# A change to a kernel

A Trainium2 kernel in raw Bass. Each change is traced through the code before it is run; then its result is given, and at the end why.

## The inputs

From the reference program:

~~~python
kernel_name = 'mk_cond_seq_d1_seqx_r4_7ba63e'
_drawn_inputs = setup_inputs
def setup_inputs(seed: int=0):
    np.random.seed(seed)
    _w = jnp.asarray
    def _rec_inputs():
        import jax
        import jax.numpy as jnp
        _rk = jax.random.key(seed)
        x = -0.0003482 + 1 * jax.random.normal(jax.random.fold_in(_rk, 1), (32, 256, 288), jnp.float32)
        _lenS = 256 - jax.random.randint(jax.random.fold_in(_rk, 7), (32,), 0, max(1, 256 // 4) + 1, jnp.int32)
        _lenS2 = 256 - jax.random.randint(jax.random.fold_in(_rk, 8), (32,), 0, max(1, 256 // 4) + 1, jnp.int32)
        cond_1152 = 0.00257642 + 1.0011 * jax.random.normal(jax.random.fold_in(_rk, 11), (32, 288), jnp.float32)
        return (x, cond_1152)
    x, cond_1152 = _rec_inputs()
    def _L0_cond_setup():
        import jax, jax.numpy as jnp
        import numpy as np
        from jax.scipy.linalg import expm
        N, D, COND_DIM = (288, 64, 288)
        B, T = (16, 256)
        def _rotation(cond, W, b):
            v = jax.nn.silu(cond) @ W.T + b
            iu, ju = jnp.triu_indices(D, k=1)
            A = jnp.zeros((cond.shape[0], D, D), dtype=v.dtype)
            A = A.at[:, iu, ju].set(v).at[:, ju, iu].set(-v)
            return expm(A)
        key = jax.random.key(seed)
        k1, k2, k3, k4, k5 = jax.random.split(key, 5)
        x = jax.random.normal(k1, (B, T, N), dtype=jnp.float32)
        cond = jax.random.normal(k2, (B, COND_DIM), dtype=jnp.float32)
        P = jax.random.normal(k3, (N, D), dtype=jnp.float32)
        n_skew = D * (D - 1) // 2
        bound = 1.0 / np.sqrt(COND_DIM)
        W = jax.random.uniform(k4, (n_skew, COND_DIM), minval=-bound, maxval=bound, dtype=jnp.float32)
        b = jax.random.uniform(k5, (n_skew,), minval=-bound, maxval=bound, dtype=jnp.float32)
        return {'x': x, 'cond': cond, 'P': P, 'W': W, 'b': b}
    _L0_cond_all = _L0_cond_setup()
    _L0_cond_in = {k: v for k, v in _L0_cond_all.items() if k in ('P', 'W', 'b')}
    del _L0_cond_all
    return {'x': x, 'cond_1152': cond_1152, 'L0_cond_P': _L0_cond_in['P'], 'L0_cond_W': _L0_cond_in['W'], 'L0_cond_b': _L0_cond_in['b']}
def setup_inputs(seed=0):
    import zlib
    import numpy as np
    out = dict(_drawn_inputs(seed))
    spreads = {}
    factors = {}
    for name, (base, spread) in spreads.items():
        noise = np.random.default_rng([zlib.crc32(name.encode()), seed]).standard_normal(out[name].shape)
        drawn = base * np.exp(spread * noise) if base else spread * noise
        out[name] = jnp.asarray(drawn.astype(out[name].dtype))
    for name, factor in factors.items():
        out[name] = (out[name] * factor).astype(out[name].dtype)
    return out
~~~

## The kernel

This version passes the check below. Parts that the changes do not touch are left out, as marked.

~~~python
from contextlib import ExitStack
import concourse.bass as bass
from concourse import mybir
F32 = mybir.dt.float32
F32R = mybir.dt.float32r
BF16 = mybir.dt.bfloat16
I32 = mybir.dt.int32
ALU = mybir.AluOpType
ACT = mybir.ActivationFunctionType
AX = mybir.AxisListType
NB = 32
T = 256
N = 288
D = 64
NC = 3
KC = N // NC
GB = 2
NG = NB // GB
BT = GB * T
NQ = NB // 2
PG = 4
NPG = NQ // PG
Q = 32
# ... lines 24 to 30 stand in the diff
NEWTON = 6
SWEEPS = 12
GENERAL_NEWTON = 24
NEWTON_TOL = 1e-4
SIGN_MARGIN = 256.0
C2, C3, C4, C5, C6 = 0.0416666571657677, 0.00138887393400706, 2.479333172713527e-05, 2.734932968796656e-07, 1.8413557053625046e-09
S1, S2, S3, S4, S5 = 0.166666591359001, 0.008333188068671657, 0.00019832099913381806, 2.7302947877662567e-06, 2.1809401449776777e-08
def rotation_kernel(nc, xb, cond, pc, pt, wd, bd, out):
    with ExitStack() as ctx:
        def sb(name, shape, dt=F32):
            return ctx.enter_context(nc.sbuf_tensor(name, shape, dt))
        def sem(name):
            return ctx.enter_context(nc.semaphore(name))
        x = sb("x", [KC, NG, NC, BT])
        def at_room(*tensors):
            with ExitStack() as room:
                return [room.enter_context(nc.sbuf_tensor(name, shape, dt)) for name, shape, dt in tensors]
        wq, xs = at_room(("wq", [KC + 1, NC, NV, BANK], F32), ("xs", [KC, 2, NC, 2, BT], F32R))
        pair = [128, NQ, 2, D]
# ... lines 50 to 55 stand in the diff
            ("fh", [128, NB, 2, D], F32R), ("em", [128, NQ, D], F32), ("tmp", [KC, 2, BT], F32),
            ("fl", [128, NB, 2, D], F32R), ("ys", [128, 2, 2, BT], F32R))
        room = sb("room", [128, 12288])
        y = sb("y", [128, NG, BT])
        pcs = sb("pcs", [KC, NC, D])
        phl = sb("phl", [KC, NC, 2, D], F32R)
        pts = sb("pts", [D, N])
        cnd = sb("cnd", [KC, NC, NB])
        cexp = sb("cexp", [KC, NC, NB])
        silu = sb("silu", [KC + 1, NC, NB])
        ident = sb("ident", [128, 128])
        neg3 = sb("neg3", [D, D])
        pos2 = sb("pos2", [D, D])
        phi = sb("phi", [D, D])
        su = sb("su", [D, D])
        suh = sb("suh", [D, D])
        colm = sb("colm", [D, 2 * D])
# ... lines 73 to 80 stand in the diff
        tm = sb("tm", [D, D])
        mm = sb("mm", [D, 2 * D])
        junk = sb("junk", [D, 2 * D])
        small = sb("small", [D, 8])
        qq = sb("qq", [D, 2 * D])
        qh = sb("qh", [D, 1])
# ... lines 87 to 97 left out
        inact = sb("inact", [D, D])
        sg = sb("sg", [128, 1])
        xd = sb("xd", [D, 2, D])
        bdx = sb("bdx", [128, 128])
        uuh = sb("uuh", [128, N], F32R)
        uul = sb("uul", [128, N], F32R)
# ... lines 104 to 110 stand in the diff
        bdb = sb("bdb", [128, NQ, 128])
        (vtri,) = at_room(("vtri", [128, 1024], F32))
        tri3, tri4 = (vtri[:, k * 512:(k + 1) * 512].rearrange("p (q j) -> p q j", q=NQ) for k in range(2))
        wst = sb("wst", [128, 2, BT], F32R)
        ps = [ctx.enter_context(nc.psum_tensor(f"ps{i}", [128, 512], F32)) for i in range(8)]
        pq = ps[0:2]
        py = ps[2:4]
        pe_ = ps[4:8]
        out_banks = (pe_[0], pq[0], pq[1]), (pe_[1], pe_[2], pe_[3])
        p_in, pt_in, c_in = sem("p_in"), sem("pt_in"), sem("c_in")
        w_in = [sem(f"w_in{i}") for i in range(4)]
        b_in = sem("b_in")
        x_in = [sem("x_in0"), sem("x_in1")]
        masks = sem("masks")
        idle_ones = sem("idle_ones")
        pool_chain = sem("pool_chain")
        ones_row = sem("ones_row")
        exp_done, silu_done = sem("exp_done"), sem("silu_done")
        dv = sem("dv")
        g_ps, gdiag, groot = sem("g_ps"), sem("gdiag"), sem("groot")
        qr_mm, qr_sb = sem("qr_mm"), sem("qr_sb")
        xs_used, y_sb = sem("xs_used"), sem("y_sb")
# ... lines 133 to 141 stand in the diff
        ex_act, ex_dve, ex_pool = sem("ex_act"), sem("ex_dve"), sem("ex_pool")
        gen_mm, gen_sb, gen_dv = sem("gen_mm"), sem("gen_sb"), sem("gen_dv")
        xtra_mm, xtra_sb = sem("xtra_mm"), sem("xtra_sb")
        final = sem("final")
        uu_mm, uu_sb = sem("uu_mm"), sem("uu_sb")
        em_sb, f_mm, f_hi, f_lo = sem("em_sb"), sem("f_mm"), sem("f_hi"), sem("f_lo")
        y_hi, y_lo_dve, y_lo_pool = sem("y_hi"), sem("y_lo_dve"), sem("y_lo_pool")
        w_mm, w_hi, w_lo = sem("w_mm"), sem("w_hi"), sem("w_lo")
        o_mm, o_dve, o_act, o_pool = sem("o_mm"), sem("o_dve"), sem("o_act"), sem("o_pool")
        stored = sem("stored")
        block = ctx.enter_context(nc.Block())
        @block.sync
        def _(sp):
# ... lines 155 to 159 left out
            sp.dma_start(wq[KC:KC + 1, 0, :, :], bd).then_inc(b_in, 16)
            for k in range(4):
# ... lines 162 to 165 left out
                sp.dma_start(wq[0:KC, :, k, :], wd[:, :, k, :]).then_inc(w_in[k], 16)
# ... lines 167 to 175 left out
            sp.wait_ge(stored, 16 * NG)
        @block.gpsimd
        def _(pool):
            n = [0]
            def link(ins):
                n[0] += 1
                ins.then_inc(pool_chain, 1)
                pool.wait_ge(pool_chain, n[0])
            link(nc.gpsimd.memset(mm[:, D:2 * D], 0.0))
            nc.gpsimd.memset(idle[:, :], 1.0).then_inc(idle_ones, 1)
# ... lines 186 to 206 stand in the diff
                                                 base=0, pattern=[[sign, Q]], channel_multiplier=-sign))
# ... lines 208 to 233 stand in the diff
                    pool.wait_ge(ex_dve, lv * NPG + (3 * NPG + g + 1))
                    nc.gpsimd.tensor_tensor(bdb[0:D, qs, 0:D], sc[0:D, qs, 1, :],
                                            onesm[0:D, 0:D].rearrange("p (a d) -> p a d", a=1).to_broadcast([D, PG, D]),
                                            ALU.mult).then_inc(ex_pool, 1)
            def y_low_odd(g):
                pool.wait_ge(y_hi, g + 1)
                nc.gpsimd.tensor_tensor(ys[:, 1, 1, :], y[:, g, :], ys[:, 1, 0, :].bitcast(F32), ALU.subtract).then_inc(y_lo_pool, 1)
            y_low_odd(1)
            for k in range(NG):
                if k % 2 == 0 and k + 3 < NG:
                    y_low_odd(k + 3)
                pool.wait_ge(o_act, k + 1)
                nc.gpsimd.tensor_tensor(x[:, k, 2, :], x[:, k, 2, :], tmp[:, k % 2, :], ALU.add).then_inc(o_pool, 1)
        def f_twice(k):
            return pe_[k][:, :].rearrange("p (b a d) -> p b a d", b=8, a=1).to_broadcast([128, 8, 2, D])
        @block.scalar
        def _(act):
            act.wait_ge(c_in, 16)
            nc.scalar.activation(cexp[:, :, :], cnd[:, :, :], ACT.Exp, scale=-1.0).then_inc(exp_done, 1)
            act.wait_ge(gdiag, 1)
            nc.scalar.activation(small[:, 1:2], small[:, 0:1], ACT.Sqrt).then_inc(groot, 1)
            act.wait_ge(p_in, 16)
            nc.scalar.activation(phl[:, :, 0, :], pcs[:, :, :], ACT.Copy).then_inc(p_hi, 1)
            for r in range(2):
# ... lines 258 to 264 stand in the diff
                        act.wait_ge(xs_used, h * 6 + (3 * r + c + 1))
                        nc.scalar.activation(xs[:, r, c, 0, :], x[:, bass.ds(h * 2 + (2 + r), 1), c, :].rearrange("p a t -> p (a t)"),
                                             ACT.Copy).then_inc(x_hi, 1)
                    nc.scalar.activation(y[:, bass.ds(h * 2 + r, 1), :].rearrange("p a t -> p (a t)"),
# ... lines 269 to 306 stand in the diff
                nc.scalar.activation(bdb[D:128, qs, D:128], sc[D:128, qs, 1, :], ACT.Copy).then_inc(ex_act, 1)
            with act.Fori(0, LEVELS) as lv:
                for g in range(NPG):
                    qs = slice(g * PG, (g + 1) * PG)
                    pg = pe_[g][:, :].rearrange("p (q k d) -> p q k d", q=PG, k=2)
                    act.wait_ge(ex_dve, lv * NPG + (4 * NPG + g + 1))
                    nc.scalar.activation(bdb[D:128, qs, D:128], sc[D:128, qs, 1, :], ACT.Copy)
                    nc.scalar.activation(sc[:, qs, 0, :], pg[:, :, 1, :], ACT.Copy, scale=4.0).then_inc(ex_act, 1)
            def y_high(g):
                if g >= 2:
                    act.wait_ge(w_mm, g - 1)
                nc.scalar.activation(ys[:, g % 2, 0, :], y[:, g, :], ACT.Copy).then_inc(y_hi, 1)
            act.wait_ge(em_sb, 2)
            y_high(0)
            def f_high(k):
                act.wait_ge(f_mm, k + 1)
                nc.scalar.activation(fh[:, k * 8:(k + 1) * 8, :, :], f_twice(k), ACT.Copy).then_inc(f_hi, 1)
# ... lines 324 to 359 left out
        def newton_pe(pe, mmsem, sbsem, k, filler=None):
            f = filler or (lambda: None)
            pe.wait_ge(sbsem, k)
            nc.tensor.matmul(pq[0][:, 0:D], gs[:, :], xx[:, 0:D], start=True, stop=True).then_inc(mmsem, 1)
            nc.tensor.matmul(pq[1][:, 0:D], ident[0:D, :], neg3[:, :], start=True, stop=False)
            f()
            pe.wait_ge(sbsem, k + 1)
            nc.tensor.matmul(pq[1][:, 0:D], xx[:, :], tm[:, :], start=False, stop=True).then_inc(mmsem, 1)
            f()
            pe.wait_ge(sbsem, k + 2)
            nc.tensor.matmul(pq[0][:, D:2 * D], mm[:, :], xx[:, D:2 * D], start=True, stop=True)
            nc.tensor.matmul(pq[0][0:D, 0:D], xx[:, D:2 * D], mm[:, 0:D], start=True, stop=True).then_inc(mmsem, 1)
            f()
# ... lines 373 to 387 left out
        def x_low(v, g, r):
            v.wait_ge(x_hi, g * 3 + 3)
            src = x[:, g, 2, :] if isinstance(g, int) else x[:, bass.ds(g, 1), 2, :].rearrange("p a t -> p (a t)")
            nc.vector.tensor_tensor(xs[:, r, 2, 1, :], src, xs[:, r, 2, 0, :].bitcast(F32), ALU.subtract).then_inc(x_lo_dve, 1)
        SWEEP_DV = 5
        def sweep_dve(v, mmsem, k, sbsem, dvsem, base, dst):
            v.wait_ge(mmsem, k)
            nc.vector.tensor_tensor_reduce(out=junk[:, 0:D], in0=pq[0][0:D, 0:D], in1=ident[0:D, 0:D],
                                           scale=-0.5, scalar=qh[:, 0:1], op0=ALU.mult, op1=ALU.add,
# ... lines 397 to 412 left out
        def general_dve(v):
            for h in range(2):
                last = nc.vector.tensor_scalar(xx[:, h * D:(h + 1) * D], ident[0:D, 0:D], small[:, 2:3], None, ALU.mult)
# ... lines 416 to 425 left out
            base = D * (GENERAL_NEWTON + 3)
# ... lines 427 to 437 left out
        def _(v):
            count = [0]
            def out_(ins):
                ins.then_inc(dv, 1)
                count[0] += 1
                return count[0]
            def start_x():
                for h in range(2):
                    last = nc.vector.tensor_scalar(xx[:, h * D:(h + 1) * D], ident[0:D, 0:D], small[:, 2:3], None, ALU.mult)
                return last
            v.wait_ge(masks, 1)
            v.wait_ge(g_ps, 1)
            nc.vector.tensor_tensor_reduce(out=junk[:, 0:D], in0=pq[0][0:D, 0:D], in1=ident[0:D, 0:D],
                                           scale=1.0, scalar=0.0, op0=ALU.mult, op1=ALU.add,
                                           accum_out=small[:, 0:1]).then_inc(gdiag, 1)
            for h in range(2):
                nc.vector.tensor_copy(gs[:, h * D:(h + 1) * D], pq[0][0:D, 0:D])
            v.wait_ge(groot, 1)
            v.wait_ge(dv, out_(nc.vector.reciprocal(small[:, 2:3], small[:, 1:2])))
            start_x().then_inc(qr_sb, 1)
            v.wait_ge(p_hi, 1)
            nc.vector.tensor_tensor(phl[:, :, 1, :], pcs[:, :, :], phl[:, :, 0, :].bitcast(F32), ALU.subtract).then_inc(p_lo, 1)
            v.wait_ge(exp_done, 1)
# ... lines 461 to 503 stand in the diff
                if NEWTON + i < NG:
                    x_low(v, NEWTON + i, i % 2)
                if i in behind:
                    behind[i]()
# ... lines 508 to 546 stand in the diff
                for h in range(2):
                    hs = slice(h * D, (h + 1) * D)
                    nc.vector.tensor_copy(bdz2[hs, qs, hs], zz[hs, qs, 0, :])
                for k, ratio in ((0, C6 / C5), (1, S5 / S4)):
# ... lines 551 to 558 stand in the diff
                qs = slice(g * PG, (g + 1) * PG)
                pg = pe_[g][:, :].rearrange("p (q k d) -> p q k d", q=PG, k=2)
# ... lines 561 to 574 stand in the diff
                v.wait_ge(ex_mm, 3 * NPG + g + 1)
                for k, factor in ((0, -2 * C3), (1, S2)):
# ... lines 577 to 582 stand in the diff
            v.wait_ge(dv, out_(nc.vector.tensor_scalar(st1[0:1, 4:5], st1[0:1, 3:4], 0.0, None, ALU.is_le)))
            v.wait_ge(dv, out_(nc.vector.scalar_tensor_tensor(out=st1[0:1, 5:6], in0=st1[0:1, 0:1], scalar=NEWTON_TOL,
                                                              in1=st1[0:1, 4:5], op0=ALU.is_le, op1=ALU.mult)))
            nc.vector.tensor_scalar(redo_qr[0:1, 0:1], st1[0:1, 5:6], -1.0, 1.0, ALU.mult, ALU.add).then_inc(flags, 1)
            v.wait_ge(flags, 1)
            v.wait_ge(more_sb, 1)
            deeper = v.value_load(more[0:1, 0:1], min_val=0, max_val=1)
            redo = v.value_load(redo_qr[0:1, 0:1], min_val=0, max_val=1)
            with v.If(redo):
                general_dve(v)
            for h in range(2):
                last = nc.vector.tensor_copy(xd[:, h, :], xx[:, 0:D])
            last.then_inc(final, 1)
            nc.vector.tensor_scalar(sg[0:D, :], uh[:, :], 0.0, -2.0, ALU.is_ge, ALU.mult).then_inc(final, 1)
            nc.vector.tensor_scalar(sg[D:128, :], uh[:, :], 0.0, -2.0, ALU.is_ge, ALU.mult).then_inc(final, 1)
            v.wait_ge(final, 3)
            nc.vector.tensor_scalar(sg[:, :], sg[:, :], 1.0, None, ALU.add).then_inc(final, 1)
            v.wait_ge(final, 4)
            for h in range(2):
# ... lines 602 to 619 stand in the diff
            with v.If(deeper):
                with v.Fori(0, EXTRA) as lv:
                    for g in range(NPG):
                        qs = slice(g * PG, (g + 1) * PG)
                        pg = pe_[g][:, :].rearrange("p (q k d) -> p q k d", q=PG, k=2)
                        v.wait_ge(xtra_mm, lv * NPG + (g + 1))
                        nc.vector.scalar_tensor_tensor(out=sc[:, qs, 1, :], in0=sc[:, qs, 1, :], scalar=2.0, in1=pg[:, :, 0, :],
                                                       op0=ALU.mult, op1=ALU.add).then_inc(xtra_sb, 1)
                        nc.vector.tensor_scalar(sc[:, qs, 0, :], pg[:, :, 1, :], 4.0, None, ALU.mult)
                        v.wait_ge(xtra_sb, lv * (2 * NPG) + (2 * g + 1))
                        for h in range(2):
                            hs = slice(h * D, (h + 1) * D)
                            last = nc.vector.tensor_copy(bdb[hs, qs, hs], sc[hs, qs, 1, :])
                        last.then_inc(xtra_sb, 1)
                v.wait_ge(xtra_sb, 2 * NPG * EXTRA)
            for k in range(2):
                qs = slice(k * 8, (k + 1) * 8)
                nc.vector.scalar_tensor_tensor(out=em[:, qs, :], in0=sc[:, qs, 0, :], scalar=-0.5, in1=sc[:, qs, 1, :],
                                               op0=ALU.mult, op1=ALU.add).then_inc(em_sb, 1)
# ... lines 639 to 665 left out
        def _(pe):
            def keep_clock(n, bank=pe_[3]):
                for _ in range(n):
                    nc.tensor.matmul(bank[:, :], idle[:, 0:128], idle[:, :], start=True, stop=True)
# ... lines 670 to 672 left out
            for c in range(NC):
                last = nc.tensor.matmul(pq[0][0:D, 0:D], pcs[:, c, :], pcs[:, c, :], start=(c == 0), stop=(c == NC - 1))
# ... lines 675 to 689 left out
            def block_fill(g, r):
                it = iter(range(NC))
                def fill():
                    y_chunk(g, r, next(it))
                    keep_clock(IDLE_N)
                return fill
            def v_product(m):
                n, c = m // NC, m % NC
                if c == 0:
                    pe.wait_ge(w_in[n], 16)
                kc = KC + 1 if c == 0 else KC
# ... lines 701 to 717 stand in the diff
            q1_pe(qr_mm)
            for j in range(SWEEPS):
                sweep_pe(pe, qr_mm, qr_sb, k + 1 + j)
# ... lines 721 to 738 stand in the diff
                for q in range(PG):
                    p = g * PG + q
# ... lines 741 to 748 stand in the diff
                for q in range(PG):
                    last = nc.tensor.matmul(pe_[g][:, q * D:(q + 1) * D], bdb[:, g * PG + q, :], zb[:, g * PG + q, 1, :],
                                            start=True, stop=True)
                last.then_inc(ex_mm, 1)
            pe.wait_ge(st_sb, 1)
            for j in range(3):
                last = nc.tensor.matmul(pq[1][0:1, j * D:(j + 1) * D], stats[:, j:j + 1], ident[0:D, 0:D], start=True, stop=True)
            last.then_inc(st_mm, 1)
# ... lines 757 to 762 stand in the diff
                pe.wait_ge(ex_dve, NPG + g + 1)
                products(g, bdz2, r1, ex_mm)
            keep_clock(IDLE_3, pq[0])
# ... lines 766 to 784 stand in the diff
                for g in range(NPG):
                    products(g, bdb, sc, xtra_mm)
                with pe.Fori(1, EXTRA) as lv:
                    for g in range(NPG):
                        pe.wait_ge(xtra_sb, lv * (2 * NPG) + (2 * g + 2 - 2 * NPG))
                        products(g, bdb, sc, xtra_mm)
            def f_products(k):
                h, q0 = k // 2, k % 2 * 8
                nc.tensor.matmul(pe_[k][:, :], bdx[h * D:(h + 1) * D, :],
# ... lines 794 to 801 left out
            for g in range(NG + 1):
                if g < NG:
# ... lines 804 to 810 left out
                    for r in range(GB):
                        b = g * GB + r
                        for k in range(2):
                            for f in (fh, fl):
                                last = nc.tensor.matmul(py[g % 2][:, r * T:(r + 1) * T],
# ... lines 816 to 819 left out
                if g >= 1:
                    k = g - 1
                    pe.wait_ge(w_lo, k + 1)
                    for c in range(NC):
# ... lines 824 to 830 left out
                        for j, uu in enumerate((uuh, uul)):
                            last = nc.tensor.matmul(bank[0:KC, :], uu[:, c * KC:(c + 1) * KC], wst[:, k % 2, :],
# ... lines 833 to 860 left out
~~~

## The check

Each version is built for the chip and then run in the instruction-level simulator with its race detector on. The run must end, and the outputs must be finite and agree with the reference within bounds. A version can fail by a data race, a semaphore race, a deadlock, NaN or inf, wrong values, a read of memory that it has not written, or a refusal by the build. The simulator fills memory that was never written with NaN and refuses most reads of bytes that still belong to an earlier tile.

## Change 1, to the kernel above

~~~diff
--- before.py
+++ after.py
@@ -24,7 +24,7 @@
 JH = Q // 2
 BANK = 512
 NV = 4
-IDLE_START, IDLE_G, IDLE_N0, IDLE_N, IDLE_S, IDLE_S2, IDLE_F, IDLE_B, IDLE_1, IDLE_2, IDLE_3, IDLE_4, IDLE_E = 6, 4, 3, 1, 0, 2, 3, 30, 4, 6, 6, 4, 8
+IDLE_START, IDLE_G, IDLE_N0, IDLE_N, IDLE_S2, IDLE_S3, IDLE_F, IDLE_B, IDLE_1, IDLE_2, IDLE_3, IDLE_4, IDLE_E = 6, 2, 3, 0, 2, 6, 3, 2, 4, 4, 4, 4, 6
 LEVELS = 3
 EXTRA = 10
 NORM_LIMIT = 21.0
@@ -50,6 +50,7 @@
         bdz, zb, zz, r1, sc, bdz2 = at_room(
             ("bdz", [128, NQ, 128], F32), ("zb", pair, F32), ("zz", pair, F32),
             ("r1", pair, F32), ("sc", pair, F32), ("bdz2", [128, NQ, 128], F32))
+        mid = bdz[:, :, :].rearrange("p q (k d) -> p q k d", k=2)
         flat = zz[:, :, :, :].rearrange("p q k d -> p (q k d)")
         v1, v2, tri1, tri2 = (flat[:, k:k + 512].rearrange("p (q j) -> p q j", q=NQ) for k in range(0, 2048, 512))
         fh, em, tmp, fl, ys = at_room(
@@ -73,8 +74,6 @@
         onesm = sb("onesm", [128, 128])
         upm = sb("upm", [128, Q])
         lom = sb("lom", [128, Q])
-        ups = sb("ups", [128, Q])
-        los = sb("los", [128, Q])
         idle = sb("idle", [128, BT], BF16)
         gs = sb("gs", [D, 2 * D])
         xx = sb("xx", [D, 2 * D])
@@ -104,7 +103,7 @@
         vsq = sb("vsq", [128, BANK])
         vss = sb("vss", [128, NB])
         cnt = sb("cnt", [128, 1])
-        nfac = sb("nfac", [128, 1])
+        nfac2 = sb("nfac2", [128, 1])
         fac = sb("fac", [128, 1])
         more = sb("more", [1, 1], I32)
         (vt,) = at_room(("vt", [Q, 2, NB, Q], F32))
@@ -133,9 +132,10 @@
         v_mm, b_sb = sem("v_mm"), sem("b_sb")
         vt_sb, vsq_done, vss_mm, v1_sb, v2_sb = sem("vt_sb"), sem("vsq_done"), sem("vss_mm"), sem("v1_sb"), sem("v2_sb")
         tri_pool = sem("tri_pool")
-        fac_sb = sem("fac_sb")
+        fac_sb, b_scaled = sem("fac_sb"), sem("b_scaled")
         p_hi, p_lo, x_hi, x_lo_pool, x_lo_dve = sem("p_hi"), sem("p_lo"), sem("x_hi"), sem("x_lo_pool"), sem("x_lo_dve")
-        bd0, bdz_clear = sem("bd0"), sem("bdz_clear")
+        bd0, bdz_clear, bdb_clear = sem("bd0"), sem("bdz_clear"), sem("bdb_clear")
+        low_act, low_sb = sem("low_act"), sem("low_sb")
         flags, more_sb = sem("flags"), sem("more_sb")
         st_mm, st_sb = sem("st_mm"), sem("st_sb")
         ex_mm = sem("ex_mm")
@@ -186,21 +186,24 @@
             link(nc.gpsimd.memset(ident[:, :], 0.0))
             nc.gpsimd.affine_select(out=ident[:, :], in_=ident[:, :], compare_op=ALU.not_equal, fill=1.0,
                                     base=0, pattern=[[-1, 128]], channel_multiplier=1).then_inc(masks, 1)
-            for dst, val in ((neg3, -3.0), (pos2, 2.0)):
+            def diagonal(dst, val):
                 link(nc.gpsimd.memset(dst[:, :], 0.0))
                 nc.gpsimd.affine_select(out=dst[:, :], in_=dst[:, :], compare_op=ALU.not_equal, fill=val,
                                         base=0, pattern=[[-1, D]], channel_multiplier=1).then_inc(masks, 1)
-            for dst, val in ((phi, -1.0), (su, 1.0), (suh, 0.5)):
+            def upper(dst, val):
                 link(nc.gpsimd.memset(dst[:, :], val))
-                last = nc.gpsimd.affine_select(out=dst[:, :], in_=dst[:, :], compare_op=ALU.is_gt, fill=0.0,
+                return nc.gpsimd.affine_select(out=dst[:, :], in_=dst[:, :], compare_op=ALU.is_gt, fill=0.0,
                                                base=0, pattern=[[1, D]], channel_multiplier=-1)
-                if dst is phi:
-                    link(last)
-                    last = nc.gpsimd.affine_select(out=dst[:, :], in_=dst[:, :], compare_op=ALU.not_equal, fill=-0.5,
-                                                   base=0, pattern=[[-1, D]], channel_multiplier=1)
-                last.then_inc(masks, 1)
+            diagonal(neg3, -3.0)
+            link(upper(phi, -1.0))
+            nc.gpsimd.affine_select(out=phi[:, :], in_=phi[:, :], compare_op=ALU.not_equal, fill=-0.5,
+                                    base=0, pattern=[[-1, D]], channel_multiplier=1).then_inc(masks, 1)
+            nc.gpsimd.memset(silu[KC:KC + 1, :, :], 1.0).then_inc(masks, 1)
+            diagonal(pos2, 2.0)
+            upper(su, 1.0).then_inc(masks, 1)
+            upper(suh, 0.5).then_inc(masks, 1)
             for dst, sign in ((upm, 1), (lom, -1)):
-                link(nc.gpsimd.memset(dst[:, :], 1.0))
+                link(nc.gpsimd.memset(dst[:, :], 2.0 ** -LEVELS))
                 for k in range(4):
                     rows = dst[k * Q:(k + 1) * Q, :]
                     link(nc.gpsimd.affine_select(out=rows, in_=rows, compare_op=ALU.is_gt, fill=0.0,
@@ -208,26 +211,26 @@
             link(nc.gpsimd.memset(colm[:, 0:D], 1.0))
             link(nc.gpsimd.memset(colm[:, D:2 * D], 0.0))
             link(nc.gpsimd.memset(onesm[:, :], 1.0))
-            nc.gpsimd.memset(silu[KC:KC + 1, :, :], 1.0).then_inc(masks, 1)
             with pool.Fori(0, NG // 2) as h:
                 for r in range(2):
                     for c in range(2):
                         pool.wait_ge(x_hi, h * 6 + (3 * r + c + 1))
                         nc.gpsimd.tensor_tensor(xs[:, r, c, 1, :], x[:, bass.ds(h * 2 + r, 1), c, :].rearrange("p a t -> p (a t)"),
                                                 xs[:, r, c, 0, :].bitcast(F32), ALU.subtract).then_inc(x_lo_pool, 1)
-            pool.wait_ge(v_mm, NV)
-            nc.gpsimd.memset(bdz[:, :, :], 0.0).then_inc(bdz_clear, 1)
             pool.wait_ge(v1_sb, 4)
+            nc.gpsimd.memset(bdb[:, :, :], 0.0).then_inc(bdb_clear, 1)
+            pool.wait_ge(v2_sb, 1)
+            for dst, src, mask in ((tri3, v2, upm), (tri4, v1, lom)):
+                nc.gpsimd.tensor_tensor(dst, src, mask[:, :].rearrange("p (a j) -> p a j", a=1).to_broadcast([128, NQ, Q]),
+                                        ALU.mult).then_inc(tri_pool, 1)
             v1_flat = v1[:, :, :].rearrange("p q j -> p (q j)")
             nc.gpsimd.tensor_tensor(vsq[:, :], v1_flat, v1_flat, ALU.mult).then_inc(vsq_done, 1)
-            nc.gpsimd.memset(bdb[:, :, :], 0.0).then_inc(bdz_clear, 1)
-            pool.wait_ge(fac_sb, 3)
-            pool.wait_ge(v2_sb, 1)
-            for dst, src, mask in ((tri3, v2, ups), (tri4, v1, los)):
-                nc.gpsimd.tensor_tensor(dst, src, mask[:, :].rearrange("p (a j) -> p a j", a=1).to_broadcast([128, NQ, Q]),
-                                        ALU.mult).then_inc(tri_pool, 1)
+            nc.gpsimd.memset(bdz[:, :, :], 0.0).then_inc(bdz_clear, 1)
             pool.wait_ge(xs_used, 3 * NG)
             nc.gpsimd.memset(bdz2[:, :, :], 0.0).then_inc(bdz_clear, 1)
+            for k, op in ((0, ALU.subtract), (1, ALU.add)):
+                pool.wait_ge(low_act, k + 1)
+                nc.gpsimd.tensor_tensor(sc[:, :, k, :], sc[:, :, k, :], zb[:, :, k, :], op).then_inc(low_sb, 1)
             with pool.Fori(0, LEVELS + 1) as lv:
                 for g in range(NPG):
                     qs = slice(g * PG, (g + 1) * PG)
@@ -258,7 +261,7 @@
                 act.wait_ge(x_in[r], 16)
                 for c in range(NC):
                     nc.scalar.activation(xs[:, r, c, 0, :], x[:, r, c, :], ACT.Copy).then_inc(x_hi, 1)
-            with act.Fori(0, NG // 2 - 1) as h:
+            def y_pair(h):
                 for r in range(2):
                     act.wait_ge(x_in[r], h * 16 + 32)
                     for c in range(NC):
@@ -269,38 +272,42 @@
                                          py[r][:, :], ACT.Copy).then_inc(y_sb, 1)
             def quadrants(r):
                 act.wait_ge(vt_sb, 2 * r + 2)
+                act.wait_ge(v_mm, NV)
                 for h in range(2):
                     k = (2 * h + r) * Q
                     nc.scalar.activation(v1[k:k + Q, :, :], vt[:, r, h * NQ:(h + 1) * NQ, :], ACT.Copy).then_inc(v1_sb, 1)
-            def y_out(g):
+            with act.Fori(0, 6) as h:
+                y_pair(h)
+            quadrants(0)
+            quadrants(1)
+            with act.Fori(6, NG // 2 - 1) as h:
+                y_pair(h)
+            for g in (NG - 2, NG - 1):
                 act.wait_ge(xs_used, 3 * g + 3)
                 nc.scalar.activation(y[:, g, :], py[g % 2][:, :], ACT.Copy).then_inc(y_sb, 1)
-            act.wait_ge(v_mm, NV)
-            quadrants(0)
-            y_out(NG - 2)
-            y_out(NG - 1)
-            quadrants(1)
-            act.wait_ge(fac_sb, 1)
-            act.wait_ge(v1_sb, 4)
             for h in range(2):
                 nc.scalar.activation(zb[h * D:h * D + Q, :, 1, Q:D], v1[h * D + Q:(h + 1) * D, :, :], ACT.Copy,
-                                     scale=fac[h * D + Q:(h + 1) * D, 0:1]).then_inc(b_sb, 1)
+                                     scale=2.0 ** -LEVELS).then_inc(b_sb, 1)
             act.wait_ge(v2_sb, 1)
             for h in range(2):
                 nc.scalar.activation(zb[h * D + Q:(h + 1) * D, :, 1, 0:Q], v2[h * D + Q:(h + 1) * D, :, :], ACT.Copy,
-                                     scale=nfac[h * D + Q:(h + 1) * D, 0:1]).then_inc(b_sb, 1)
+                                     scale=-2.0 ** -LEVELS).then_inc(b_sb, 1)
             act.wait_ge(b_sb, 8)
-            act.wait_ge(bdz_clear, 2)
+            act.wait_ge(bdb_clear, 1)
             nc.scalar.activation(bdb[D:128, :, D:128], zb[D:128, :, 1, :], ACT.Copy).then_inc(bd0, 1)
+            act.wait_ge(fac_sb, 1)
             for g in range(NPG):
                 qs = slice(g * PG, (g + 1) * PG)
                 act.wait_ge(ex_mm, g + 1)
                 nc.scalar.activation(zb[:, qs, 0, :], pe_[g][:, 0:PG * D].rearrange("p (q d) -> p q d", q=PG),
-                                     ACT.Copy, scale=-1.0).then_inc(ex_act, 1)
+                                     ACT.Copy, scale=nfac2[:, 0:1]).then_inc(ex_act, 1)
+                nc.scalar.activation(zb[:, qs, 1, :], zb[:, qs, 1, :], ACT.Copy, scale=fac[:, 0:1]).then_inc(b_scaled, 1)
             for g in range(NPG):
                 act.wait_ge(ex_mm, NPG + g + 1)
                 nc.scalar.activation(zz[:, g * PG:(g + 1) * PG, :, :].rearrange("p q k d -> p (q k d)"), pe_[g][:, :],
                                      ACT.Copy).then_inc(ex_act, 1)
+            for k, factor in ((0, -2 * C2), (1, S1)):
+                nc.scalar.activation(sc[:, :, k, :], zz[:, :, k, :], ACT.Copy, scale=factor).then_inc(low_act, 1)
             for g in range(NPG):
                 qs = slice(g * PG, (g + 1) * PG)
                 act.wait_ge(ex_dve, 3 * NPG + g + 1)
@@ -461,43 +468,47 @@
             v.wait_ge(dv, out_(nc.vector.tensor_scalar(cexp[:, :, :], cexp[:, :, :], 1.0, None, ALU.add)))
             v.wait_ge(dv, out_(nc.vector.reciprocal(cexp[:, :, :], cexp[:, :, :])))
             nc.vector.tensor_tensor(silu[0:KC, :, :], cnd[:, :, :], cexp[:, :, :], ALU.mult).then_inc(silu_done, 1)
-            v.wait_ge(masks, 7)
+            def v_out(n):
+                r, j0 = n // 2, n % 2 * JH
+                v.wait_ge(v_mm, n + 1)
+                nc.vector.transpose(vt[:, r, :, j0:j0 + JH].rearrange("p b j -> p j b"),
+                                    pe_[n][0:NB, :].rearrange("p (j i) -> p j i", j=JH)).then_inc(vt_sb, 1)
+            v.wait_ge(masks, 4)
             with v.Fori(0, NEWTON // 2 - 1) as i:
                 for r in range(2):
                     newton_dve(v, qr_mm, qr_sb, i * 6 + 3 * r)
                     x_low(v, i * 2 + r, r)
+            v.wait_ge(masks, 7)
             newton_dve(v, qr_mm, qr_sb, 3 * (NEWTON - 2))
             x_low(v, NEWTON - 2, 0)
             newton_dve(v, qr_mm, qr_sb, 3 * (NEWTON - 1), check=True)
             x_low(v, NEWTON - 1, 1)
+            v_out(0)
             v.wait_ge(gdiag, 2)
             nc.vector.tensor_reduce(stats[:, 0:1], junk[:, 0:D], AX.X, ALU.max, apply_absolute_value=True)
             k = 3 * NEWTON + 1
             q1_dve(v, qr_mm, k, qr_sb, dv, count[0])
             count[0] += 2
-            def v_out(n):
-                r, j0 = n // 2, n % 2 * JH
-                v.wait_ge(v_mm, n + 1)
-                nc.vector.transpose(vt[:, r, :, j0:j0 + JH].rearrange("p b j -> p j b"),
-                                    pe_[n][0:NB, :].rearrange("p (j i) -> p j i", j=JH)).then_inc(vt_sb, 1)
-            def v_mirror():
+            def mirror():
                 v.wait_ge(v1_sb, 4)
                 nc.vector.transpose(v2[:, :, :].rearrange("p q j -> p (q j)"), v1[:, :, :].rearrange("p q j -> p (q j)")).then_inc(v2_sb, 1)
-            def v_scale():
-                v.wait_ge(vss_mm, 1)
+            def triangles():
+                v.wait_ge(v2_sb, 1)
+                for dst, src, mask in ((tri1, v1, upm), (tri2, v2, lom)):
+                    out_(nc.vector.tensor_tensor(dst, src, mask[:, :].rearrange("p (a j) -> p a j", a=1).to_broadcast([128, NQ, Q]), ALU.mult))
+                tri_count.append(count[0])
+            def upper_blocks():
+                v.wait_ge(dv, tri_count[0])
                 for h in range(2):
-                    last = out_(nc.vector.tensor_reduce(vss[:, h * NQ:(h + 1) * NQ], pe_[1 + h][:, :].rearrange("p (q j) -> p q j", q=NQ),
-                                                        AX.X, ALU.add))
-                v.wait_ge(dv, last)
-                v.wait_ge(dv, out_(nc.vector.tensor_reduce(cnt[:, :], vss[:, :], AX.X, ALU.max)))
-                nc.vector.tensor_scalar(more[0:1, 0:1], cnt[0:1, :], NORM_LIMIT ** 2, None, ALU.is_gt).then_inc(more_sb, 1)
-                v.wait_ge(dv, out_(nc.vector.tensor_scalar(fac[:, :], cnt[:, :], NORM_LIMIT ** 2, (2.0 ** -EXTRA - 1.0) * 2.0 ** -LEVELS,
-                                                           ALU.is_gt, ALU.mult)))
-                v.wait_ge(dv, out_(nc.vector.tensor_scalar(fac[:, :], fac[:, :], 2.0 ** -LEVELS, None, ALU.add)))
-                nc.vector.tensor_scalar(nfac[:, :], fac[:, :], -1.0, None, ALU.mult).then_inc(fac_sb, 1)
-                nc.vector.tensor_scalar(ups[:, :], upm[:, :], fac[:, 0:1], None, ALU.mult).then_inc(fac_sb, 1)
-                nc.vector.tensor_scalar(los[:, :], lom[:, :], fac[:, 0:1], None, ALU.mult).then_inc(fac_sb, 1)
-            behind = {1: lambda: v_out(0), 3: lambda: v_out(1), 6: lambda: v_out(2), 9: lambda: v_out(3), 10: v_mirror, 11: v_scale}
+                    rows = slice(h * D, h * D + Q)
+                    nc.vector.tensor_tensor(zb[rows, :, 1, 0:Q], tri1[rows, :, :], tri2[rows, :, :], ALU.subtract).then_inc(b_sb, 1)
+            def lower_blocks():
+                v.wait_ge(tri_pool, 2)
+                for h in range(2):
+                    rows, other = slice(h * D, h * D + Q), slice(h * D + Q, (h + 1) * D)
+                    nc.vector.tensor_tensor(zb[other, :, 1, Q:D], tri3[rows, :, :], tri4[rows, :, :], ALU.subtract).then_inc(b_sb, 1)
+            tri_count = []
+            behind = {1: lambda: v_out(1), 4: lambda: v_out(2), 7: lambda: v_out(3), 8: mirror, 9: triangles, 10: upper_blocks}
             for i in range(SWEEPS):
                 sweep_dve(v, qr_mm, k + 1 + i, qr_sb, dv, count[0], ul)
                 count[0] += SWEEP_DV
@@ -508,39 +519,39 @@
             k += SWEEPS + 1
             sweep_dve(v, qr_mm, k, qr_sb, dv, count[0], ul2)
             count[0] += SWEEP_DV
-            v.wait_ge(fac_sb, 3)
-            v.wait_ge(v2_sb, 1)
-            for dst, src, mask in ((tri1, v1, ups), (tri2, v2, los)):
-                last = out_(nc.vector.tensor_tensor(dst, src,
-                                                    mask[:, :].rearrange("p (a j) -> p a j", a=1).to_broadcast([128, NQ, Q]), ALU.mult))
+            lower_blocks()
+            v.wait_ge(b_sb, 8)
+            v.wait_ge(bdb_clear, 1)
+            nc.vector.tensor_copy(bdb[0:D, :, 0:D], zb[0:D, :, 1, :]).then_inc(bd0, 1)
+            v.wait_ge(vss_mm, 1)
+            for h in range(2):
+                last = out_(nc.vector.tensor_reduce(vss[:, h * NQ:(h + 1) * NQ], py[h][:, :].rearrange("p (q j) -> p q j", q=NQ),
+                                                    AX.X, ALU.add))
             v.wait_ge(dv, last)
-            for h in range(2):
-                rows = slice(h * D, h * D + Q)
-                nc.vector.tensor_tensor(zb[rows, :, 1, 0:Q], tri1[rows, :, :], tri2[rows, :, :], ALU.subtract).then_inc(b_sb, 1)
-            v.wait_ge(tri_pool, 2)
-            for h in range(2):
-                rows, other = slice(h * D, h * D + Q), slice(h * D + Q, (h + 1) * D)
-                nc.vector.tensor_tensor(zb[other, :, 1, Q:D], tri3[rows, :, :], tri4[rows, :, :], ALU.subtract).then_inc(b_sb, 1)
-            v.wait_ge(b_sb, 8)
-            v.wait_ge(bdz_clear, 2)
-            nc.vector.tensor_copy(bdb[0:D, :, 0:D], zb[0:D, :, 1, :]).then_inc(bd0, 1)
+            v.wait_ge(dv, out_(nc.vector.tensor_reduce(cnt[:, :], vss[:, :], AX.X, ALU.max)))
+            nc.vector.tensor_scalar(more[0:1, 0:1], cnt[0:1, :], NORM_LIMIT ** 2, None, ALU.is_gt).then_inc(more_sb, 1)
+            v.wait_ge(dv, out_(nc.vector.tensor_scalar(fac[:, :], cnt[:, :], NORM_LIMIT ** 2, 2.0 ** -EXTRA - 1.0, ALU.is_gt, ALU.mult)))
+            v.wait_ge(dv, out_(nc.vector.tensor_scalar(fac[:, :], fac[:, :], 1.0, None, ALU.add)))
+            nc.vector.scalar_tensor_tensor(out=nfac2[:, :], in0=fac[:, :], scalar=-1.0, in1=fac[:, :], op0=ALU.mult, op1=ALU.mult).then_inc(fac_sb, 1)
             v.wait_ge(qr_sb, k + 1)
             v.wait_ge(dv, out_(nc.vector.tensor_tensor(junk[:, :], ul[:, :], ul2[:, :], ALU.subtract)))
             v.wait_ge(dv, out_(nc.vector.tensor_scalar(small[:, 4:5], hp[:, :], 2.0, 1.0, ALU.mult, ALU.add)))
             v.wait_ge(dv, out_(nc.vector.tensor_reduce(small[:, 5:6], junk[:, :], AX.X, ALU.max, apply_absolute_value=True)))
             v.wait_ge(dv, out_(nc.vector.tensor_scalar(stats[:, 1:2], small[:, 5:6], SIGN_MARGIN, None, ALU.mult)))
             nc.vector.tensor_reduce(stats[:, 2:3], small[:, 4:5], AX.X, ALU.max, apply_absolute_value=True, negate=True).then_inc(st_sb, 1)
-            def diag_from_psum(dst, g, scale):
+            def diag_from_psum(dst, g):
                 qs = slice(g * PG, (g + 1) * PG)
                 for h in range(2):
                     last = nc.vector.tensor_scalar(
                         dst[h * D:(h + 1) * D, qs, h * D:(h + 1) * D],
-                        pe_[g][h * D:(h + 1) * D, 0:PG * D].rearrange("p (q d) -> p q d", q=PG), scale, None, ALU.mult)
+                        pe_[g][h * D:(h + 1) * D, 0:PG * D].rearrange("p (q d) -> p q d", q=PG),
+                        nfac2[h * D:(h + 1) * D, 0:1], None, ALU.mult)
                 return last
-            v.wait_ge(bdz_clear, 3)
+            v.wait_ge(bdz_clear, 2)
+            v.wait_ge(fac_sb, 1)
             for g in range(NPG):
                 v.wait_ge(ex_act, g + 1)
-                diag_from_psum(bdz, g, -1.0).then_inc(ex_dve, 1)
+                diag_from_psum(bdz, g).then_inc(ex_dve, 1)
             for g in range(NPG):
                 qs = slice(g * PG, (g + 1) * PG)
                 v.wait_ge(ex_act, NPG + g + 1)
@@ -551,8 +562,9 @@
                     last = nc.vector.scalar_tensor_tensor(out=r1[:, qs, k, :], in0=zz[:, qs, k, :], scalar=ratio, in1=zb[:, qs, k, :],
                                                           op0=ALU.mult, op1=ALU.add)
                 last.then_inc(ex_dve, 1)
+            v.wait_ge(ex_mm, 2 * NPG)
             for k, ratio in ((0, C4 / C3), (1, S3 / S2)):
-                last = out_(nc.vector.scalar_tensor_tensor(out=sc[:, :, k, :], in0=zz[:, :, k, :], scalar=ratio, in1=zb[:, :, k, :],
+                last = out_(nc.vector.scalar_tensor_tensor(out=mid[:, :, k, :], in0=zz[:, :, k, :], scalar=ratio, in1=zb[:, :, k, :],
                                                            op0=ALU.mult, op1=ALU.add))
             v.wait_ge(dv, last)
             for g in range(NPG):
@@ -561,14 +573,9 @@
                 v.wait_ge(ex_mm, 2 * NPG + g + 1)
                 for k, factor in ((0, C5 / C3), (1, S4 / S2)):
                     last = nc.vector.scalar_tensor_tensor(out=r1[:, qs, k, :], in0=pg[:, :, k, :], scalar=factor,
-                                                          in1=sc[:, qs, k, :], op0=ALU.mult, op1=ALU.add)
+                                                          in1=mid[:, qs, k, :], op0=ALU.mult, op1=ALU.add)
                 last.then_inc(ex_dve, 1)
-            v.wait_ge(ex_dve, 3 * NPG)
-            out_(nc.vector.scalar_tensor_tensor(out=sc[:, :, 0, :], in0=zz[:, :, 0, :], scalar=-2 * C2, in1=zb[:, :, 0, :],
-                                                op0=ALU.mult, op1=ALU.subtract))
-            out_(nc.vector.scalar_tensor_tensor(out=sc[:, :, 1, :], in0=zz[:, :, 1, :], scalar=S1, in1=zb[:, :, 1, :],
-                                                op0=ALU.mult, op1=ALU.add))
-            v.wait_ge(dv, count[0])
+            v.wait_ge(low_sb, 2)
             for g in range(NPG):
                 qs = slice(g * PG, (g + 1) * PG)
                 pg = pe_[g][:, :].rearrange("p (q k d) -> p q k d", q=PG, k=2)
@@ -577,6 +584,14 @@
                     last = nc.vector.scalar_tensor_tensor(out=sc[:, qs, k, :], in0=pg[:, :, k, :], scalar=factor,
                                                           in1=sc[:, qs, k, :], op0=ALU.mult, op1=ALU.add)
                 last.then_inc(ex_dve, 1)
+            def double(lv):
+                for g in range(NPG):
+                    qs = slice(g * PG, (g + 1) * PG)
+                    pg = pe_[g][:, :].rearrange("p (q k d) -> p q k d", q=PG, k=2)
+                    v.wait_ge(ex_mm, lv * NPG + (4 * NPG + g + 1))
+                    nc.vector.scalar_tensor_tensor(out=sc[:, qs, 1, :], in0=sc[:, qs, 1, :], scalar=2.0, in1=pg[:, :, 0, :],
+                                                   op0=ALU.mult, op1=ALU.add).then_inc(ex_dve, 1)
+            double(0)
             v.wait_ge(st_mm, 1)
             v.wait_ge(dv, out_(nc.vector.tensor_reduce(st1[0:1, 0:3], pq[1][0:1, 0:3 * D].rearrange("p (k d) -> p k d", k=3), AX.X, ALU.max)))
             v.wait_ge(dv, out_(nc.vector.tensor_tensor(st1[0:1, 3:4], st1[0:1, 1:2], st1[0:1, 2:3], ALU.add)))
@@ -602,18 +617,13 @@
                 for k in range(2):
                     nc.vector.tensor_scalar(bdx[h * D:(h + 1) * D, k * D:(k + 1) * D], xx[:, D:2 * D], sg[0:D, 0:1], None,
                                             ALU.mult).then_inc(final, 1)
+            with v.Fori(1, LEVELS) as lv:
+                double(lv)
             v.wait_ge(uu_mm, 1)
             nc.vector.tensor_scalar(uuh[:, :], pq[1][:, 0:N], sg[:, 0:1], None, ALU.mult).then_inc(uu_sb, 1)
             v.wait_ge(uu_sb, 1)
             nc.vector.scalar_tensor_tensor(out=uul[:, :], in0=pq[1][:, 0:N], scalar=sg[:, 0:1], in1=uuh[:, :].bitcast(F32),
                                            op0=ALU.mult, op1=ALU.subtract).then_inc(uu_sb, 1)
-            with v.Fori(0, LEVELS) as lv:
-                for g in range(NPG):
-                    qs = slice(g * PG, (g + 1) * PG)
-                    pg = pe_[g][:, :].rearrange("p (q k d) -> p q k d", q=PG, k=2)
-                    v.wait_ge(ex_mm, lv * NPG + (4 * NPG + g + 1))
-                    nc.vector.scalar_tensor_tensor(out=sc[:, qs, 1, :], in0=sc[:, qs, 1, :], scalar=2.0, in1=pg[:, :, 0, :],
-                                                   op0=ALU.mult, op1=ALU.add).then_inc(ex_dve, 1)
             v.wait_ge(ex_act, (3 + LEVELS) * NPG)
             v.wait_ge(ex_pool, (1 + LEVELS) * NPG)
             v.wait_ge(ex_dve, (4 + LEVELS) * NPG)
@@ -701,17 +711,18 @@
                 ins = nc.tensor.matmul(pe_[n][0:NB, :], silu[0:kc, c, :], wq[0:kc, c, n, :], start=(c == 0), stop=(c == NC - 1))
                 if c == NC - 1:
                     ins.then_inc(v_mm, 1)
-            pe.wait_ge(masks, 7)
+            pe.wait_ge(masks, 4)
             keep_clock(IDLE_G)
             newton_pe(pe, qr_mm, qr_sb, 1, lambda: keep_clock(IDLE_N0))
             pe.wait_ge(p_lo, 1)
-            newton_pe(pe, qr_mm, qr_sb, 4, block_fill(0, 0))
-            newton_pe(pe, qr_mm, qr_sb, 7, block_fill(1, 1))
             pe.wait_ge(silu_done, 1)
             pe.wait_ge(b_in, 16)
+            for j in range(2):
+                newton_pe(pe, qr_mm, qr_sb, 4 + 3 * j, block_fill(j, j))
+                v_product(j)
             for j in range(3):
                 newton_pe(pe, qr_mm, qr_sb, 10 + 3 * j, block_fill(2 + j, j % 2))
-                v_product(j)
+                v_product(j + 2)
             pe.wait_ge(pt_in, 16)
             k = 3 * NEWTON + 1
             pe.wait_ge(qr_sb, k)
@@ -721,18 +732,19 @@
                 if j + NEWTON - 1 < NG:
                     for c in range(NC):
                         y_chunk(j + NEWTON - 1, (j + NEWTON - 1) % 2, c)
-                if j + 3 < NC * NV:
-                    v_product(j + 3)
-                elif j == SWEEPS - 1:
-                    pe.wait_ge(vsq_done, 1)
-                    for h in range(2):
-                        last = nc.tensor.matmul(pe_[1 + h][:, :], onesm[h * D:(h + 1) * D, :], vsq[h * D:(h + 1) * D, :], start=True, stop=True)
-                    last.then_inc(vss_mm, 1)
+                if j + NEWTON - 1 < NC * NV:
+                    v_product(j + NEWTON - 1)
                 else:
                     pe.wait_ge(vt_sb, 1)
-                    keep_clock(IDLE_S2, pe_[0])
+                    keep_clock(IDLE_S2 if j + NEWTON - 1 < NG else IDLE_S3, pe_[0])
             k += SWEEPS + 1
             sweep_pe(pe, qr_mm, qr_sb, k)
+            keep_clock(IDLE_S3, pe_[0])
+            pe.wait_ge(vsq_done, 1)
+            pe.wait_ge(y_sb, NG)
+            for h in range(2):
+                last = nc.tensor.matmul(py[h][:, :], onesm[h * D:(h + 1) * D, :], vsq[h * D:(h + 1) * D, :], start=True, stop=True)
+            last.then_inc(vss_mm, 1)
             def products(g, left, right, done, idle_after=0):
                 if idle_after:
                     keep_clock(idle_after)
@@ -741,8 +753,6 @@
                     last = nc.tensor.matmul(pe_[g][:, q * 2 * D:(q + 1) * 2 * D], left[:, p, :],
                                             right[:, p, :, :].rearrange("p k d -> p (k d)"), start=True, stop=True)
                 last.then_inc(done, 1)
-            pe.wait_ge(more_sb, 1)
-            deeper = pe.value_load(more[0:1, 0:1], min_val=0, max_val=1)
             keep_clock(IDLE_B, pe_[0])
             pe.wait_ge(bd0, 2)
             for g in range(NPG):
@@ -757,6 +767,7 @@
             keep_clock(IDLE_1, pq[0])
             for g in range(NPG):
                 pe.wait_ge(ex_dve, g + 1)
+                pe.wait_ge(b_scaled, g + 1)
                 products(g, bdz, zb, ex_mm)
             keep_clock(IDLE_2, pq[0])
             for g in range(NPG):
@@ -766,19 +777,25 @@
             for g in range(NPG):
                 pe.wait_ge(ex_dve, 2 * NPG + g + 1)
                 products(g, bdz2, r1, ex_mm)
+            keep_clock(IDLE_4, pq[0])
+            def double(lv):
+                for g in range(NPG):
+                    pe.wait_ge(ex_act, lv * NPG + (2 * NPG + g + 1))
+                    pe.wait_ge(ex_pool, lv * NPG + (g + 1))
+                    products(g, bdb, sc, ex_mm)
+            double(0)
+            double(1)
+            pe.wait_ge(more_sb, 1)
+            deeper = pe.value_load(more[0:1, 0:1], min_val=0, max_val=1)
             pe.wait_ge(flags, 1)
             redo = pe.value_load(redo_qr[0:1, 0:1], min_val=0, max_val=1)
             with pe.If(redo):
                 general_pe(pe)
+            for lv in range(2, LEVELS):
+                double(lv)
             pe.wait_ge(final, 1)
             nc.tensor.matmul(pq[1][:, 0:N], xd[:, :, :].rearrange("p k d -> p (k d)"), pts[:, :],
                              start=True, stop=True).then_inc(uu_mm, 1)
-            keep_clock(IDLE_4, pq[0])
-            with pe.Fori(0, LEVELS) as lv:
-                for g in range(NPG):
-                    pe.wait_ge(ex_act, lv * NPG + (2 * NPG + g + 1))
-                    pe.wait_ge(ex_pool, lv * NPG + (g + 1))
-                    products(g, bdb, sc, ex_mm)
             pe.wait_ge(ex_pool, NPG * (1 + LEVELS))
             pe.wait_ge(ex_act, (3 + LEVELS) * NPG)
             with pe.If(deeper):
~~~

### Trace

1. Diff, in order.
 - Constants: idle counts change, `IDLE_S3` replaces `IDLE_S`.
 - `mid` is a view of `bdz`; `ups`/`los` go; `nfac` becomes `nfac2`.
 - New semaphores: `b_scaled`, `bdb_clear`, `low_act`, `low_sb`.
 - Pool: mask order changes, `upm`/`lom` hold 2^-3, clears reorder, and a new `sc` combine appears.
 - ACT: `y_pair`, `quadrants` moved, constant scales, in-place scaling of `zb[...,1,:]`, and a new `sc` from `zz`.
 - DVE: `v_out(0)` moves, triangles go inside sweeps, the norm comes later, and doublings move.
 - PE: v products start two earlier, the norm sum uses `py`, and doublings are unrolled around the redo block.

2. Masks. The increments are ident 1, neg3 2, phi 3, silu row 4, pos2 5, su 6, suh 7. PE's `masks, 4` covers the ones row that `v_product(0)` reads. `upm`, `lom` and `colm` now come after count 7. Could `triangles` read `upm` unwritten? Pool's link waits put these fills before its `x_lo_pool` increments. PE's y matmuls consume those halves (their wait lines are left out), `xs_used` reaches ACT in `y_pair(5)`, and `quadrants` raises `v1_sb`, on which `mirror` waits. `colm` follows the same path through PE and `qr_mm`. Ordered, given that y path.

3. Overlays. Each `at_room` starts where the next plain tensor lies. In bytes: `wq` 0-24576, `xs` 24576-49152, `bdz` 0-8192, `zb` 8192-16384, `zz` 16384-24576, `r1` to 32768, `sc` to 40960, `bdz2` to 49152. `vt` (8192) lies under `bdb`. v1 and v2 lie in `zz`, over `wq`; `act.wait_ge(v_mm, NV)` inside `quadrants` means every `wq` read is done. The `bdb` clear waits `v1_sb, 4`, so all `vt` reads are done. The `bdz` clear follows the same wait.

4. Deadlock around the moved quadrants? v products number 2+3 in Newton, then j+5 for j=0..6, so `v_mm` = 4 at sweep 6. `v_out(3)` runs at DVE i=7, after `x_low(13)`, which needs `x_hi` 42 from `y_pair(5)`. That needs `xs_used` 36, group 11, done at PE sweep 6. Then `vt_sb` = 4 frees `quadrants(1)`, and `y_pair(6)` supplies groups 14 and 15 before PE needs them in sweeps 9 and 10. No cycle.

5. ACT dropped `act.wait_ge(v1_sb, 4)` before reading v1, which ACT itself wrote. Is another path left? DVE `mirror` (i=8) waits `v1_sb, 4`; DVE's sweep 9 follows; PE sweep 10 waits on `qr_sb`, then does group 15; ACT waits `xs_used` 48 for g=15 before the `zb` copies. That chain orders the read.

6. `dv` bookkeeping: `triangles` adds two through `out_`, after the `SWEEP_DV` addition, so the next base includes them. `tri_count` is taken then and awaited in `upper_blocks`. `b_sb` = 2+2+4 = 8. Closed.

7. Norm sum: `py[h]` is overwritten after `pe.wait_ge(y_sb, NG)`, and y copies number 12+2+2 = 16. Pool's `vsq` precedes `vsq_done`. `fac` is waited through `dv`, and `fac_sb` 1 covers `nfac2` for ACT and DVE.

8. Values. `zb` starts at B·2^-3, its square is multiplied by -fac², and `zb[...,1,:]` by fac after `ex_mm` g+1, when PE has read it. PE's second pass waits `b_scaled`. Same mathematics as before.

9. `mid` overwrites `bdz` after `v.wait_ge(ex_mm, 2 * NPG)`, when PE has finished the pass that reads `bdz`. DVE reads `mid` after `v.wait_ge(dv, last)`. Pool's combine waits `low_act`, DVE's use of `sc` waits `low_sb, 2`, and `sc` over `xs` is safe since ACT saw `xs_used` 48.

10. New ACT pair. The loop writes `zz[:, g * PG:(g + 1) * PG, :, :]` for g=0..3, incrementing `ex_act` to 5..8. The very next instruction is `activation(sc[:, :, k, :], zz[:, :, k, :], ACT.Copy, scale=factor)`, reading all 16 blocks, including 12-15 written by the instruction just before. Does a wait stand between? The last one is `act.wait_ge(ex_mm, NPG + g + 1)` with g=3, that is 8, before the final write. Nothing awaits `ex_act` 8, and no instruction lies between to carry a detour as in step 5.

11. Does ACT's own order suffice? The Trainium skill's VectorE page reports that same-engine read-after-write with no semaphore reads stale data, names a ScalarE accumulator result used as the next op's scale as another case, and says the vendor compiler wants a semaphore there. Its ScalarE page has back-to-back ACTIVATEs overlapping by about 93 ns. The kernel agrees: the removed `act.wait_ge(v1_sb, 4)` awaited a semaphore only ACT increments, and DVE awaits its own `dv`, `final`, `uu_sb` and `fac_sb`. So the write of `zz` at g=3 and the read at k=0 are unordered.

12. Doublings. PE `double(0)` and `double(1)` precede the redo load; DVE `double(0)` precedes it too. PE `double(1)` needs `ex_act` 13-16, which ACT gives after `ex_dve` 17-20 from DVE `double(0)`. PE `double(2)` needs DVE `double(1)`, after both redo blocks. `ex_mm` 17-28 matches. `uu_mm` follows on both sides. No cycle, and the `pe_` banks stay ordered through ACT.

13. Weighing. Counts, overlays, values and the doubling order hold on the printed lines. One place does not: ACT reads `zz` straight after writing it, with no wait. The race detector should meet this on every run, as no schedule puts an ordering edge there. The forecast is a data race on `zz`; the doubt is whether the detector lets ACT's in-order queue stand as an order.

Verdict before the run: it fails with a data race (chance of passing: 17 in 100).

### Result

The version failed with a data race.

~~~text
RaceCondition: Single-core race (core 0)
READ(zz) without proper synchronization with prior op WRITE(zz) which is Activation instruction #85, but this READ is only synchronized with Activation instructions through #84.
Prior Instruction I-508 : ACT Activation wait:S[ex_mm]>=5 out=[dt.float32@zz_set:[[2048, 128], [1, 512]]] in=[dt.float32@ps4_set:[[512, 128], [1, 512]], 0, 1, 0] func=ActivationFunctionType.Copy  update:S[ex_act]++1
Current Instruction I-515 : ACT Activation out=[dt.float32@sc_set:[[2048, 128], [128, 16], [1, 64]]] in=[dt.float32@zz_set:[[2048, 128], [128, 16], [1, 64]], 0, -0.0833333143315354, 0] func=ActivationFunctionType.Copy  update:S[low_act]++1
~~~

## Trying a fix

Steps 10 and 11 found this fault: I-515 is the `low_act` pair's k=0 read of `zz`. The message names I-508, the g=0 write (`ex_mm` 5); all four writes, not only g=3, lack an awaited `ex_act`. ACT must await count 8.

~~~diff
--- before.py
+++ after.py
@@ -307,4 +307,5 @@
                 nc.scalar.activation(zz[:, g * PG:(g + 1) * PG, :, :].rearrange("p q k d -> p (q k d)"), pe_[g][:, :],
                                      ACT.Copy).then_inc(ex_act, 1)
+            act.wait_ge(ex_act, 2 * NPG)
             for k, factor in ((0, -2 * C2), (1, S1)):
                 nc.scalar.activation(sc[:, :, k, :], zz[:, :, k, :], ACT.Copy, scale=factor).then_inc(low_act, 1)
~~~

The two loops before the pair raise `ex_act` by 4 each, so count 8 means that all four `zz` writes have landed. Those increments come from ACT instructions already issued, so the wait cannot deadlock, and later ones follow it. No count or space changes. Pool's combine and the last `sc` pass already wait on `low_act` and `low_sb`. The remaining doubt is a second fault hidden behind the first, perhaps on left-out lines. Chance of passing: 85 in 100.

The patched version passed the check.

The pass confirms that the awaited count closes this race, without deadlock; the patched version was not run on a chip. The wait cures the fault and adds no needless order, since each read takes in blocks of all four groups. The cause's "lack an awaited `ex_act`" holds for ACT alone: DVE awaits it in `v.wait_ge(ex_act, NPG + g + 1)`.

## Why change 1 failed

On ACT, queue order alone does not order a read after a write; the reader needs a wait that covers the writer's completion, for instance on the writer's own count or through other engines, as in step 5, or an explicit drain. The message applies that rule. Before the change DVE was the printed reader of `zz`, behind its own `ex_act` wait.

Chip harm is unclear (not run): at the ScalarE page's 0.833 ns per element, the read reaches block 12 after about 640 ns, against a stated overlap of about 93 ns.

The trace in hindsight. Steps 10 and 11 decided it: the pair, the missing wait and the rule are the message's own. The trace dwells on the g=3 write, a narrower account than the message bears out.

One clause is false as written: step 10's "Nothing awaits `ex_act` 8" holds for ACT only, since DVE awaits 8 at g=3. That wait does not order ACT's read, so the forecast stands.

Step 13's doubt, whether the detector takes ACT's queue order as an order, is settled: it does not. The patched version passes with one added wait, so the simulator finds no second fault in the rest of the change. Steps 2 and 5 rested on PE and DVE lines left out, namely the y matmul and sweep waits.

To carry over. When work moves from one engine to the engine that produced its input, check that the new reader still comes after the producer's completion, by a wait on its count, by a chain of waits that includes it or by an explicit drain. The old cross-engine wait does not move with it.
